# A change to a kernel

A Trainium2 kernel in raw Bass. Each change is traced through the code before it is run; then its result is given, and at the end why.

## The inputs

From the reference program:

~~~python
kernel_name = 'mk_seq_postln_d2_jaxref_r8_a6da7d'
~~~

The reference program's inputs, by name, type and shape:

~~~text
L0_attn_x: float32 [8, 512, 128]
L0_attn_w_qkv: float32 [384, 128]
L0_attn_w_fc: float32 [128, 128]
L0_attn_b_fc: float32 [128]
L0_attn_gamma: float32 [128]
L0_attn_beta: float32 [128]
L0_ffn_ln1_scale: float32 [128]
L0_ffn_ln1_shift: float32 [128]
L0_ffn_wq: float32 [128, 128]
L0_ffn_wk: float32 [128, 128]
L0_ffn_wv: float32 [128, 128]
L0_ffn_wo: float32 [128, 128]
L0_ffn_bo: float32 [128]
L0_ffn_ln2_scale: float32 [128]
L0_ffn_ln2_shift: float32 [128]
L0_ffn_gate_w: float32 [128, 8]
L0_ffn_w1: float32 [8, 128, 256]
L0_ffn_w2: float32 [8, 128, 256]
L0_ffn_w3: float32 [8, 256, 128]
L1_attn_Wq: float32 [128, 128]
L1_attn_Wk: float32 [128, 128]
L1_attn_Wv: float32 [128, 128]
L1_attn_Wr: float32 [128, 128]
L1_attn_u_bias: float32 [16, 8]
L1_attn_v_bias: float32 [16, 8]
L1_ffn_U1: float32 [128, 32]
L1_ffn_V1: float32 [32, 512]
L1_ffn_b1: float32 [512]
L1_ffn_U2: float32 [512, 32]
L1_ffn_V2: float32 [32, 128]
L1_ffn_b2: float32 [128]
~~~

## The kernel

This version passes the check below. Parts that the changes do not touch are left out, as marked.

~~~python
from contextlib import ExitStack
import concourse.bass as bass
from concourse import mybir
F32 = mybir.dt.float32
BF16 = mybir.dt.bfloat16
U32 = mybir.dt.uint32
F32R = mybir.dt.float32r
ACT = mybir.ActivationFunctionType
ALU = mybir.AluOpType
AX_X = mybir.AxisListType.X
P = 128
NB = 8
L = 512
NT = L // P
H = 16
DH = 8
G = 4
# ... lines 18 to 23 left out
NE = 8
# ... lines 25 to 31 left out
TG = G * NT
# ... lines 33 to 35 left out
class Chain:
    def __init__(self, eng, sem, n, per):
        self.eng, self.sem, self.n, self.per, self.k = eng, sem, n, per, 0
    def step(self, ins):
        self.k += 1
        ins.then_inc(self.sem, 1)
        self.eng.wait_ge(self.sem, self.n * self.per + self.k)
    def done(self):
        assert self.k == self.per, (self.k, self.per)
class Semaphores:
    def __init__(self, nc, earlier=None):
        self.nc, self.all = nc, []
        self.earlier = earlier
# ... lines 49 to 51 left out
    def block(self, ctx):
        if self.earlier is not None:
            self.nc.clear_and_free_semaphores(self.earlier.all)
        return ctx.enter_context(self.nc.Block())
# ... lines 56 to 58 left out
def row_on_all(v, width=P):
    return bass.AP(tensor=v.tensor, offset=v.offset, ap=[[0, P], [1, width]])
class Norm:
    def __init__(self, ctx, nc, sems, name):
        self.stats = ctx.enter_context(nc.sbuf_tensor(name + "_stats", [P, NT, 6], F32))
        self.mv = ctx.enter_context(nc.sbuf_tensor(name + "_mv", [P, NT, 2], F32))
        self.rstd = ctx.enter_context(nc.sbuf_tensor(name + "_rstd", [P, NT], F32))
        self.var_eps = ctx.enter_context(nc.sbuf_tensor(name + "_var_eps", [P, NT], F32))
        self.consts = ctx.enter_context(nc.sbuf_tensor(name + "_consts", [P, 2, NT], F32))
        self.consts_set = sems.new(name + "_consts_set")
        self.eps_added = sems.new(name + "_eps_added")
        self.passes = sems.new(name + "_passes")
        self.stats_ready = sems.new(name + "_stats_ready")
        self.var_ready = sems.new(name + "_var_ready")
        self.rstd_ready = sems.new(name + "_rstd_ready")
    def moments(self, dve, x, count):
        for t in range(NT):
            last = dve.bn_stats(self.stats[:, t, :], x[:, t, :])
        last.then_inc(self.stats_ready, 1)
        dve.wait_ge(self.stats_ready, count)
        dve.sem_inc(self.passes, 1)
        for t in range(NT):
            last = dve.bn_aggr(self.mv[:, t, :], self.stats[:, t, :])
        last.then_inc(self.var_ready, 1)
    def root(self, pool, count):
        pool.wait_ge(self.var_ready, count)
        pool.tensor_tensor(self.var_eps[:, :], self.mv[:, :, 1], self.consts[:, 0, :], ALU.add)\
            .then_inc(self.eps_added, 1)
        pool.wait_ge(self.eps_added, count)
        pool.tensor_tensor(self.rstd[:, :], self.var_eps[:, :], self.consts[:, 1, :], ALU.pow)\
            .then_inc(self.rstd_ready, 1)
    def constants(self, pool):
        pool.memset(self.consts[:, 0, :], EPS).then_inc(self.consts_set, 1)
        pool.memset(self.consts[:, 1, :], -0.5).then_inc(self.consts_set, 1)
        pool.wait_ge(self.consts_set, 2)
    def apply(self, dve, out, x, count):
        dve.wait_ge(self.rstd_ready, count)
        for t in range(NT):
            last = dve.tensor_scalar(out[:, t, :], x[:, t, :], self.mv[:, t, 0:1], self.rstd[:, t:t + 1],
                                     ALU.subtract, ALU.mult)
# ... lines 99 to 104 stand in the diff
        def sem(name):
            return sems.new("a_" + name)
        wqkv = sb("wqkv", [P, 3, P])
        wfc = sb("wfc", [P, P])
        ident = sb("ident", [P, P])
# ... lines 110 to 118 stand in the diff
        xsum = sb("xsum", [P, 2])
        vsum = sb("vsum", [P, P])
        mx = sb("mx", [P, NT])
# ... lines 122 to 318 stand in the diff
    with ExitStack() as ctx:
        def sb(nm, shape, dt=F32):
            return ctx.enter_context(nc.sbuf_tensor(f"{name}_{nm}", shape, dt))
        def sem(nm):
            return sems.new(f"{name}_{nm}")
        w = sb("w", [P, NC + 1, P])
        sc = sb("scale", [P, 2])
        bias = sb("bias", [P, NC])
        ident = sb("ident", [P, P])
        z = sb("z", [P, 2, NT, P])
        zT = sb("zT", [P, L])
        part1 = sb("part1", [P, 2, NC, L], BF16)
        part2 = sb("part2", [P, 2, NC, L], BF16)
        part3 = sb("part3", [P, 2, NC, L], BF16)
        rest1 = sb("rest1", [P, NC, L])
        v9 = sb("v9", [P, 2, NT, H * VW])
        ps_zT = ctx.enter_context(nc.psum_tensor(f"{name}_ps_zT", [P, L], F32))
        ps_c = [ctx.enter_context(nc.psum_tensor(f"{name}_ps_c{c}", [P, L], F32)) for c in range(NC)]
        ps_v = ctx.enter_context(nc.psum_tensor(f"{name}_ps_v", [P, NT * P], F32))
        if positions is not None:
            w_rT, r_in, r_stack = positions
            wr = sb("wr", [P, P])
            r = sb("r", [P, 2, L])
            r_part = [sb(f"r_part{i}", [P, 2, L], BF16) for i in range(3)]
            r_rest = sb("r_rest", [P, 2, L])
            ps_r = ctx.enter_context(nc.psum_tensor(f"{name}_ps_r", [P, 2, L], F32))
            r_loaded = sem("r_loaded")
            r_ps = sem("r_ps")
            r_split = sem("r_split")
            r_stored = sem("r_stored")
        consts = sem("consts")
# ... lines 350 to 353 left out
        v_ps = sem("v_ps")
# ... lines 355 to 360 left out
        stored = [sem("stored0"), sem("stored1")]
# ... lines 362 to 364 left out
        n_const = 16 * (NC + 2 + (2 if scale is not None else 0) + sum(b is not None for b in biases))
# ... lines 366 to 370 left out
        def term_stores(eng, n, s, c, signal):
            parts = (part1, part2, part3)
            for t, which in enumerate(tables[c]):
                dst = stacks_out[c][n, DH * t:DH * t + DH, :, :].rearrange("d h n -> h d n")
                eng.dma_start(dst, parts[which][:, s, c, :]).then_inc(signal, 16)
        @block.sync
        def _(sp):
            for c in range(NC + 1):
                sp.dma_start(w[:, c, :], w_in[c]).then_inc(consts, 16)
            sp.dma_start(ident[:, :], ident_in).then_inc(consts, 16)
            if scale is not None:
                sp.dma_start(sc[:, 0:1], scale.rearrange("(d o) -> d o", o=1)).then_inc(consts, 16)
                sp.dma_start(sc[:, 1:2], shift.rearrange("(d o) -> d o", o=1)).then_inc(consts, 16)
            for c in range(NC):
                if biases[c] is not None:
                    sp.dma_start(bias[:, c:c + 1], biases[c].rearrange("(d o) -> d o", o=1)).then_inc(consts, 16)
            for s in range(2):
                sp.dma_start(z[:, s, :, :], z_in[s]).then_inc(z_loaded[s], 16)
                sp.sem_inc(stored[s], STORES)
                sp.sem_inc(v_stored[s], 16)
# ... lines 391 to 393 left out
            with sp.Fori(0, NB // 2) as it:
                for s in range(2):
# ... lines 396 to 400 left out
                    for c in range(NSP):
                        sp.wait_ge(part3_ready, NC * (n + 1) + c + 1)
                        term_stores(sp, n, s, c, stored[s])
            for s in range(2):
                sp.wait_ge(stored[s], STORES * (NB // 2 + 1))
# ... lines 406 to 408 left out
        def _(pool):
            for c in range(NC):
                if biases[c] is None:
                    pool.memset(bias[:, c:c + 1], 0.0).then_inc(ones_set, 1)
            pool.memset(v9[:, :, :, :], 1.0).then_inc(ones_set, 1)
            pool.sem_inc(pool_slots, 2)
# ... lines 415 to 419 left out
            with pool.Fori(0, NB // 2) as it:
                for s in range(2):
# ... lines 422 to 425 left out
                    pool.sem_inc(pool_slots, 1)
# ... lines 427 to 429 left out
        def _(pe):
# ... lines 431 to 436 left out
            with pe.Fori(0, NB // 2) as it:
                for s in range(2):
                    n = 2 * it + s
                    pe.wait_ge(z_loaded[s], 16 * it + 16)
                    for t in range(NT):
                        last = pe.transpose(ps_zT[:, t * P:(t + 1) * P], z[:, s, t, :], ident[:, :])
# ... lines 443 to 447 left out
                    for t in range(NT):
                        last = pe.matmul(ps_v[:, t * P:(t + 1) * P], zT[:, t * P:(t + 1) * P], w[:, NC, :],
                                         start=True, stop=True)
                    last.then_inc(v_ps, 1)
        @block.scalar
        def _(act):
            act.wait_ge(consts, n_const)
            act.wait_ge(ones_set, n_set)
            with act.Fori(0, NB // 2) as it:
                for s in range(2):
                    n = 2 * it + s
                    act.wait_ge(zT_ps, n + 1)
                    if scale is not None:
                        act.activation(zT[:, :], ps_zT[:, :], ACT.Identity, bias=sc[:, 1:2], scale=sc[:, 0:1])\
                            .then_inc(zT_sb, 1)
                    else:
                        act.activation(zT[:, :], ps_zT[:, :], ACT.Copy).then_inc(zT_sb, 1)
                    act.wait_ge(stored[s], STORES * (it + 1))
                    act.wait_ge(pool_slots, n + 1)
                    for c in range(NC):
                        act.wait_ge(c_ps, NC * n + c + 1)
                        act.activation(part1[:, s, c, :], ps_c[c][:, :], ACT.Identity, bias=bias[:, c:c + 1])\
                            .then_inc(part1_ready, 1)
                    act.wait_ge(v_ps, n + 1)
                    act.wait_ge(v_stored[s], 16 * (it + 1))
                    act.activation(v9[:, s, :, :].rearrange("p t (h v) -> p (t h) v", v=VW)[:, :, 0:DH],
                                   ps_v[:, :].rearrange("p (g d) -> p g d", d=DH), ACT.Copy).then_inc(v_sb, 1)
                    for c in range(NC):
                        act.wait_ge(rest1_ready, NC * (n + 1) + c + 1)
                        act.activation(part2[:, s, c, :], rest1[:, c, :], ACT.Copy).then_inc(part2_ready, 1)
        @block.vector
        def _(dve):
            dve.sem_inc(rest1_ready, NC)
            dve.sem_inc(part3_ready, NC)
            if positions is not None:
# ... lines 483 to 485 left out
                dve.tensor_tensor(r_rest[:, :, :], ps_r[:, :, :], r_part[0][:, :, :], ALU.subtract)\
# ... lines 487 to 490 left out
                dve.tensor_tensor(r_rest[:, :, :], r_rest[:, :, :], r_part[1][:, :, :], ALU.subtract)\
# ... lines 492 to 496 left out
            with dve.Fori(0, NB // 2) as it:
                for s in range(2):
                    n = 2 * it + s
                    dve.wait_ge(part3_ready, NC * (n + 1))
                    for c in range(NC):
                        dve.wait_ge(part1_ready, NC * n + c + 1)
                        dve.scalar_tensor_tensor(out=rest1[:, c, :], in0=ps_c[c][:, :], scalar=bias[:, c:c + 1],
# ... lines 504 to 509 left out
def phase_causal(nc, sems, qk_stacks, v9_in, mask_in, ident_in, ctx_out):
    SCALE = DH ** -0.5
# ... lines 512 to 517 left out
    BANKS = 3
    SLOTS = 8
    AHEAD = 3
# ... lines 521 to 523 left out
    NR = len(ROW_FILLS)
    LOWEST = -3.0e38
    AT = 256
# ... lines 527 to 529 left out
    with ExitStack() as ctx:
        def sb(name, shape, dt=F32):
            return ctx.enter_context(nc.sbuf_tensor("c_" + name, shape, dt))
        def sem(name):
            return sems.new("c_" + name)
        def bank(name, shape):
            return ctx.enter_context(nc.psum_tensor("c_" + name, shape, F32))
# ... lines 537 to 540 left out
        ident = sb("ident", [P, P])
# ... lines 542 to 544 left out
        mx = sb("mx", [P, 2, G * NT])
        mrow = sb("mrow", [G * NT, 2, 2, P], BF16)
        probs = sb("probs", [P, 2, 2, 1280])
# ... lines 548 to 552 left out
        consts = sem("consts")
# ... lines 554 to 557 left out
        max_ready = sem("max_ready")
# ... lines 559 to 563 left out
        exp_done = sem("exp_done")
# ... lines 565 to 568 left out
        stored = [sem("stored0"), sem("stored1")]
        marks = sem("marks")
# ... lines 571 to 585 left out
        def steps(step, eng):
            with eng.Fori(0, ROUNDS - 1) as it:
                for s in range(SLOTS):
                    step(it, s, SLOTS)
            for s in range(SLOTS):
                step(ROUNDS - 1, s, SLOTS - 1 - s)
        @block.sync
        def _(sp):
            def step(it, s, left):
                n = SLOTS * it + s
                if left >= 2:
                    sp.wait_ge(m_split, n + 3)
                    load_maxima(sp, (s + 2) % SLOTS)
                sp.wait_ge(out_sb, n + 2)
                for b in range(NT):
                    for e in range(2):
                        at = 32 * (NT - 1 - b if e else b)
                        sp.dma_start(ctx_out.rearrange("n (e p) r i -> n e r p i", e=2)[n, e][:, :, b * P:(b + 1) * P],
                                     osb[at:at + VW, s % 2, :, e, :])\
                            .then_inc(stored[s % 2], 16)
# ... lines 606 to 610 left out
            sp.dma_start(ident[:, :], ident_in).then_inc(consts, 16)
            for s in range(2):
                sp.sem_inc(stored[s], 2 * STORES)
# ... lines 614 to 620 left out
            for s in range(2):
                sp.wait_ge(stored[s], STORES * (NI // 2 + 2))
        @block.tensor
        def _(pe):
            def row_tiles(n, s, p, t, turned=False):
                ps = ps_rows[(NR * p + t) % 2]
# ... lines 627 to 649 left out
            def turn_maxima(n, s):
                pe.wait_ge(max_ready, n + 1)
                return pe.transpose(ps_rows[1][0:G * NT, 0, AT:AT + P], mx[:, s % 2, :], ident[:, :])
            def key_tiles(n, s, p, f):
                e, c = FILLS[f]
                ps = ps_keys[f % BANKS]
                at = slice(ROWS * e, ROWS * e + SK + 2)
                pe.wait_ge(exp_done, NF * (2 * n + p) + f + 1)
# ... lines 658 to 674 left out
            def step(it, s, left):
                n = SLOTS * it + s
                s1, s2, s3, s4 = ((s + i) % SLOTS for i in (1, 2, AHEAD, AHEAD + 1))
                for p in range(2):
# ... lines 679 to 684 left out
                    elif left == 2 and p == 1:
                        pe.wait_ge(max_read, 2 * NR * (n + AHEAD) + 2)
# ... lines 687 to 692 left out
                    else:
                        nxt = (n + 1, s1, 0)
                        if left >= AHEAD + 1:
                            pe.wait_ge(loaded[s4], LOADS * (it + (s + AHEAD + 1) // SLOTS + 1))
# ... lines 697 to 703 left out
                    if p == 0:
                        pe.wait_ge(out_sb, n + 1)
                        pe.sem_inc(marks, 1)
# ... lines 707 to 715 left out
            pe.wait_ge(loaded[AHEAD], LOADS)
# ... lines 717 to 722 left out
        def _(act):
            def exponentials(n, p, f):
                e, c = FILLS[f]
                width = sum(WIDTH[j] for j in KEYS[c])
                at = OFF[KEYS[c][0]]
                act.wait_ge(keys_ps, NF * (2 * n + p) + f + 1)
                act.activation(probs[:, p, e, at:at + width], ps_keys[f % BANKS][:, 0:width], ACT.Exp, scale=SCALE)\
                    .then_inc(exp_done, 1)
# ... lines 731 to 735 left out
            def step(it, s, left):
                n = SLOTS * it + s
                for p in range(2):
                    act.wait_ge(pair_done, 2 * n + p + 1)
                    for f in range(NF):
                        exponentials(n, p, f)
                        if p == 0 and f == 1:
                            take(n - 1, s - 1, SLOTS // 2 * it + (s - 1) // 2)
# ... lines 744 to 756 left out
            def step(it, s, left):
                n = SLOTS * it + s
                for p in range(2):
                    for c in range(len(KEYS)):
                        keep(n, p, c)
                    if p == 0 and left >= FIRST:
                        load(pool, n + FIRST, (s + FIRST) % SLOTS)
# ... lines 764 to 769 left out
        def _(dve):
            def maxima(n, s, p, t, turned=False):
                dve.wait_ge(rows_ps, 2 * NR * n + NR * p + t + 1)
                ps = ps_rows[(NR * p + t) % 2]
# ... lines 774 to 790 left out
            def split_maxima(n, s):
                turned = ps_rows[1][0:G * NT, 0, AT:AT + P]
# ... lines 793 to 829 left out
def phase_merge(nc, sems, ctx_in, x_in, w_in, b_in, ident_in, base_out, z_out, name):
    with ExitStack() as ctx:
        def sb(nm, shape, dt=F32):
            return ctx.enter_context(nc.sbuf_tensor(f"{name}_{nm}", shape, dt))
        def sem(nm):
            return sems.new(f"{name}_{nm}")
        SETS = 3
        w = sb("w", [P, P])
        bo = sb("bo", [P, P])
        ident = sb("ident", [P, P])
# ... lines 840 to 843 left out
        xb = sb("xb", [P, NB, NT, P])
# ... lines 845 to 850 left out
        norm = Norm(ctx, nc, sems, name + "_norm")
        ps = [ctx.enter_context(nc.psum_tensor(f"{name}_ps{i}", [P, L], F32)) for i in range(SETS)]
# ... lines 853 to 855 left out
        ident_loaded = sem("ident_loaded")
        den_loaded = sem("den_loaded")
        num_loaded = [sem(f"num_loaded{n}") for n in range(NB)]
        x_loaded = [sem(f"x_loaded{n}") for n in range(NB)]
# ... lines 860 to 864 left out
        a_ps = sem("a_ps")
# ... lines 866 to 871 left out
        stored = sem("stored")
# ... lines 873 to 887 left out
        def _(act):
# ... lines 889 to 895 left out
            for n in range(NB):
                act.wait_ge(xa_ready, n + 1)
                act.wait_ge(minus_ready, n + 1)
                for t in range(NT):
                    last = act.activation(z[:, n, t, :], xa[:, n, t, :], ACT.Identity, bias=minus[:, n, t:t + 1],
                                          scale=norm.rstd[:, t:t + 1])
                last.then_inc(z_ready, 1)
        @block.gpsimd
        def _(pool):
# ... lines 905 to 908 left out
            AHEAD = 3
# ... lines 910 to 981 left out
def phase_experts(nc, sems, z_in, base_in, scale, shift, gate_in, w1_in, w2_in, w3_in, iota_in, ident_in,
                  weights_out, x_out):
    with ExitStack() as ctx:
        def sb(name, shape, dt=F32):
            return ctx.enter_context(nc.sbuf_tensor("e_" + name, shape, dt))
        def sem(name):
            return sems.new("e_" + name)
# ... lines 989 to 995 left out
        sc = sb("scale", [P, 2])
        ident = sb("ident", [P, P])
# ... lines 998 to 1002 left out
        scores = sb("scores", [P, NT, NE])
# ... lines 1004 to 1018 left out
        norm = Norm(ctx, nc, sems, "e_norm")
        ps_t = ctx.enter_context(nc.psum_tensor("e_ps_t", [P, L], F32))
        ps_s = ctx.enter_context(nc.psum_tensor("e_ps_s", [P, 512], F32))
# ... lines 1022 to 1024 left out
        consts = sem("consts")
# ... lines 1026 to 1037 left out
        s_ps = sem("scores_ps")
# ... lines 1039 to 1043 left out
        marks = sem("marks")
        a_ps = sem("a_ps")
# ... lines 1046 to 1055 left out
        stored = [sem("stored0"), sem("stored1")]
        n_const = 16 * 5
        block = sems.block(ctx)
        def steps(step, eng):
            for s in range(2):
                step(0, s, s == 0, True)
            with eng.Fori(0, NB // 2 - 2) as it:
                for s in range(2):
                    step(it + 1, s, False, True)
            for s in range(2):
                step(NB // 2 - 1, s, False, s == 0)
# ... lines 1067 to 1082 left out
            def step(it, s, first, ahead):
                n = 2 * it + s
                sp.wait_ge(zT_ps, n + 1)
                load_z((n + 2) % NB, s)
                if ahead:
                    spread_weights(n + 1, 1 - s)
                if not first:
                    sp.wait_ge(acc_ready, n)
                    load_base((n + 1) % NB, 1 - s)
                if not first:
                    store(n - 1, 1 - s)
# ... lines 1094 to 1121 left out
            def step(it, s, first, ahead):
                n = 2 * it + s
                for e in range(NE):
                    if e == 0 and ahead:
                        low_tokens(n + 1, 1 - s)
                    if e == 3 and not first:
                        norm.root(pool, n)
# ... lines 1129 to 1218 left out
            def step(it, s, first, ahead):
                n = 2 * it + s
                for e in range(NE):
                    if e + 2 < NE or ahead:
                        activate(NE * n + e + 2)
                    if e == 0 and ahead:
                        turn(n + 1, 1 - s)
                    if e == 0 and not first:
                        take_sums(n - 1, 1 - s)
                    if e == 1 and ahead:
                        weigh(n + 1)
# ... lines 1230 to 1238 left out
        def _(dve):
            def best(n):
                chain = Chain(dve, best_chain, n, 2)
# ... lines 1242 to 1249 left out
            def weights(n):
                chain = Chain(dve, weight_chain, n, 3)
# ... lines 1252 to 1331 left out
def phase_last(nc, sems, x_in, u1T_in, v1_in, b1_in, u2_in, v2_in, b2_in, ident_in, out):
    KF = FF // P
    assert KF * RANK == P
    with ExitStack() as ctx:
        def sb(name, shape, dt=F32):
            return ctx.enter_context(nc.sbuf_tensor("f_" + name, shape, dt))
        def sem(name):
            return sems.new("f_" + name)
# ... lines 1340 to 1346 left out
        ident = sb("ident", [P, P])
        x = sb("x", [P, 2, NT, P])
        xb = sb("xb", [P, NB, NT, P])
        xT = sb("xT", [P, 2, L])
        hT = sb("hT", [P, KF, L])
        qT = sb("qT", [P, L])
        t1 = sb("t1", [P, 2, NT, P])
        y = sb("y", [P, 2, NT, P])
        norm = Norm(ctx, nc, sems, "f_norm")
        ps_xT = ctx.enter_context(nc.psum_tensor("f_ps_xT", [P, L], F32))
        ps_h = [ctx.enter_context(nc.psum_tensor(f"f_ps_h{i}", [P, L], F32)) for i in range(KF)]
        ps_q = ctx.enter_context(nc.psum_tensor("f_ps_q", [P, L], F32))
        ps_y = ctx.enter_context(nc.psum_tensor("f_ps_y", [P, L], F32))
        consts = sem("consts")
        loaded = [sem("loaded0"), sem("loaded1")]
        xT_ps = sem("xT_ps")
        xT_sb = sem("xT_sb")
# ... lines 1364 to 1367 left out
        q_ps = sem("q_ps")
        q_sb = sem("q_sb")
# ... lines 1370 to 1373 left out
        stored = [sem("stored0"), sem("stored1")]
        N_CONST = 16 * (6 + KF)
        block = sems.block(ctx)
        def steps(step, eng):
            with eng.Fori(0, NB // 2 - 1) as it:
                for s in range(2):
                    step(it, s, 2)
            for s in range(2):
                step(NB // 2 - 1, s, 1 - s)
# ... lines 1383 to 1418 left out
            def step(it, s, left):
                n = 2 * it + s
                if left >= 2:
                    add_b2(n + 2, s)
                norm.root(pool, n + 1)
# ... lines 1424 to 1446 left out
            def step(it, s, left):
                n = 2 * it + s
                if left >= 1:
                    hidden(n + 1, 1 - s)
                if left >= 2:
                    turn(n + 2, s, it + 2)
                pe.wait_ge(q_sb, n + 1)
                pe.wait_ge(y_read, n + 1)
                for t in range(NT):
                    last = pe.matmul(ps_y[:, t * P:(t + 1) * P], qT[:, t * P:(t + 1) * P], v2[:, :],
                                     start=True, stop=True)
                last.then_inc(y_ps, 1)
                if left >= 1:
                    reduced(n + 1)
# ... lines 1461 to 1482 left out
            def turned(n, s):
                dve.wait_ge(xT_ps, n + 1)
                dve.tensor_copy(xT[:, s, :], ps_xT[:, :]).then_inc(xT_sb, 1)
# ... lines 1486 to 1488 left out
            def step(it, s, left):
                n = 2 * it + s
                if left >= 2:
                    turned(n + 2, s)
                dve.wait_ge(y_ps, n + 1)
                dve.wait_ge(xb_ready, n + 1)
                dve.tensor_tensor(t1[:, s, :, :], ps_y[:, :].rearrange("p (t d) -> p t d", t=NT),
                                  xb[:, n, :, :], ALU.add).then_inc(y_read, 1)
                if left >= 1:
                    copy_reduced(n + 1)
                dve.wait_ge(y_read, n + 2)
                norm.moments(dve, t1[:, s, :, :], n + 1)
                dve.wait_ge(stored[s], 16 * (it + 1))
                norm.apply(dve, y[:, s, :, :], t1[:, s, :, :], n + 1).then_inc(out_ready, 1)
# ... lines 1503 to 1509 left out
def phase_relative(nc, sems, qu_stacks, qv_stacks, k_stacks, v9_in, r_stack, ident_in, skew_dram, ctx_out):
    SCALE = DH ** -0.5
    BANK = 512
    NBK = -(-CW // BANK)
    BANKS = 3
# ... lines 1515 to 1518 left out
    with ExitStack() as ctx:
        def sb(name, shape, dt=F32):
            return ctx.enter_context(nc.sbuf_tensor("r_" + name, shape, dt))
        def sem(name):
            return sems.new("r_" + name)
        def bank(name):
            return ctx.enter_context(nc.psum_tensor("r_" + name, [P, 512], F32))
# ... lines 1526 to 1530 left out
        ident = sb("ident", [P, P])
        wide = sb("wide", [P, 2, 2, CW])
        shifted = sb("shifted", [P, 2, TG, L])
        mx = sb("mx", [P, TG])
        probs = sb("probs", [P, 2, NT, L])
# ... lines 1536 to 1540 left out
        consts = sem("consts")
# ... lines 1542 to 1551 left out
        marks = sem("marks")
# ... lines 1553 to 1555 left out
        exp_done = sem("exp_done")
        head_done = sem("head_done")
        out_sb = sem("out_sb")
        stored = sem("stored")
        block = sems.block(ctx)
        def steps(step, eng):
            for j in range(STEP):
                step(0, j, j == 0, 4)
            with eng.Fori(1, NB - 1) as it:
                for j in range(STEP):
                    step(it, j, False, 4)
            for j in range(STEP):
                step(NB - 1, j, False, STEP - 1 - j)
# ... lines 1569 to 1769 left out
            def step(it, j, first, left):
                n, s = STEP * it + j, j % 2
                for u in range(TG):
                    if u % HT == 0:
                        dve.wait_ge(skewed[s][u // HT], 16 * uses(it, j))
                    dve.wait_ge(ac_ps, TG * n + u + 1)
                    dve.sem_inc(marks, 1)
                    dve.tensor_tensor_reduce(out=shifted[:, s, u, :], in0=ps_ac[u % 2][:, :],
                                             in1=shifted[:, s, u, :], scale=1.0, scalar=LOWEST,
                                             op0=ALU.add, op1=ALU.max, accum_out=mx[:, u:u + 1])\
                        .then_inc(ac_used, 1)
                    take_maximum(n, s, u)
# ... lines 1782 to 1798 left out
    x1, z1, base, z2, x2, x3 = (dram(name, tokens) for name in ("x1", "z1", "base", "z2", "x2", "x3"))
# ... lines 1800 to 1806 left out
    sems = Semaphores(nc)
    phase_attention(nc, sems, x, w_qkvT, w_fcT, b_fc, gamma, beta, ident, x1, z1)
    sems = Semaphores(nc, sems)
    phase_project(nc, sems, z1, ln1_scale, ln1_shift, [wq, wk, wv], [None, None], [TERMS_Q, TERMS_K], ident,
                  stacks[0:2], v9[0], "b", (rel_wrT, positions, r_stack))
    sems = Semaphores(nc, sems)
    phase_causal(nc, sems, qk_stacks, v9[0], mask, ident, sums[0])
    sems = Semaphores(nc, sems)
    phase_merge(nc, sems, sums[0], x1, wo, bo, ident, base, z2, "m")
    sems = Semaphores(nc, sems)
    phase_experts(nc, sems, z2, base, ln2_scale, ln2_shift, gate_w, w1, w2, w3, iota, ident, weights, x2)
    sems = Semaphores(nc, sems)
    phase_project(nc, sems, x2, None, None, [rel_wqT, rel_wqT, rel_wkT, rel_wvT], [u_bias, v_bias, None],
                  [TERMS_Q, TERMS_Q, TERMS_K], ident, stacks[2:5], v9[1], "d")
    sems = Semaphores(nc, sems)
    phase_relative(nc, sems, stacks[2], stacks[3], stacks[4], v9[1], r_stack, ident, skew, sums[1])
    sems = Semaphores(nc, sems)
    phase_merge(nc, sems, sums[1], x2, ident, None, ident, None, x3, "n")
    sems = Semaphores(nc, sems)
# ... lines 1826 to 1881 left out
~~~

## The check

Each version is built for the chip and then run in the instruction-level simulator with its race detector on. The run must end, and the outputs must be finite and agree with the reference within bounds. A version can fail by a data race, a semaphore race, a deadlock, NaN or inf, wrong values, a read of memory that it has not written, or a refusal by the build. The simulator fills memory that was never written with NaN and refuses most reads of bytes that still belong to an earlier tile. The race detector takes semaphore waits and drains, with what follows from them, as order. Queue order serves between TensorE's matmuls and transposes, except in the row-tile case below; on another engine it does not order a compute instruction's write after an earlier compute instruction's read, whatever the distance. It also counts as data races, when nothing orders them, two engines on one PSUM bank and 32-partition quadrant, reads included; two matmuls from different row tiles of one tiling mode into one bank and quadrant; and two Pool instructions in which different Q7 cores both read or both write the same 16 partitions, the cores being counted from each operand's start partition. A wait on an engine's compute instruction covers its earlier compute instructions. Most reads of SBUF or PSUM bytes last written under another tensor's name are refused, padding included.

## Change 1, to the kernel above

~~~diff
--- before.py
+++ after.py
@@ -99,6 +99,7 @@
         return last
 def phase_attention(nc, sems, x_in, w_qkvT, w_fcT, b_fc, gamma, beta, ident_in, x1_out, z1_out):
     SCALE = P ** -0.5
+    CHAIN = 4
     with ExitStack() as ctx:
         def sb(name, shape, dt=F32):
             return ctx.enter_context(nc.sbuf_tensor("a_" + name, shape, dt))
@@ -110,9 +111,9 @@
         bfc = sb("bfc", [P, P])
         gam = sb("gam", [P, P])
         bet = sb("bet", [P, P])
-        x = sb("x", [P, 2, NT, P])
-        xb = sb("xb", [P, 2, NT, P])
-        xbeta = sb("xbeta", [P, 2, NT, P])
+        x = sb("x", [P, NB, NT, P])
+        xb = sb("xb", [P, NB, NT, P])
+        xbeta = sb("xbeta", [P, NB, NT, P])
         xT = sb("xT", [P, L])
         qT = sb("qT", [P, 2, L])
         kT = sb("kT", [P, 2, L])
@@ -122,197 +123,257 @@
         negm = sb("negm", [P, NT])
         rowsum = sb("rowsum", [P, NT])
         rinv = sb("rinv", [P, NT])
-        attsum = sb("attsum", [P, 2, NT])
-        probs = sb("probs", [P, 2, NT, L])
-        att = sb("att", [P, 2, L])
+        attsum = sb("attsum", [P, NT])
+        probs = sb("probs", [P, NT, L])
         h = sb("h", [P, NT, P])
         h2 = sb("h2", [P, NT, P])
-        x1 = sb("x1", [P, 2, NT, P])
-        z1 = sb("z1", [P, 2, NT, P])
+        x1 = sb("x1", [P, NB, NT, P])
+        z1 = sb("z1", [P, NB, NT, P])
+        factor = sb("factor", [P, 2, NT])
         norm = Norm(ctx, nc, sems, "a_norm")
-        ps = [ctx.enter_context(nc.psum_tensor(f"a_ps{i}", [P, 512], F32)) for i in range(8)]
-        consts = sem("consts")
-        x_in_s = [sem("x_loaded0"), sem("x_loaded1")]
-        x_free = sem("x_free")
+        norm2 = Norm(ctx, nc, sems, "a_norm2")
+        ps_xT, ps_q, ps_k, ps_fc, *ps_s = [ctx.enter_context(nc.psum_tensor(f"a_ps{i}", [P, 512], F32))
+                                          for i in range(8)]
+        x_loaded = [sem(f"x_loaded{n}") for n in range(NB)]
+        ident_loaded = sem("ident_loaded")
+        wqkv_loaded = sem("wqkv_loaded")
+        wfc_loaded = sem("wfc_loaded")
+        bfc_loaded = sem("bfc_loaded")
+        gam_loaded = sem("gam_loaded")
+        bet_loaded = sem("bet_loaded")
         xb_ready = sem("xb_ready")
+        xbeta_ready = sem("xbeta_ready")
         xT_ps = sem("xT_ps")
         xT_sb = sem("xT_sb")
-        qk_ps = sem("qk_ps")
+        q_ps = sem("q_ps")
+        k_ps = sem("k_ps")
         v_ps = sem("v_ps")
         q_sb = sem("q_sb")
         k_sb = sem("k_sb")
         vsum_sb = sem("vsum_sb")
         s_ps = sem("scores_ps")
         negm_ready = sem("negm_ready")
-        p_sb = sem("probs_sb")
-        rinv_ready = sem("rinv_ready")
-        att_done = sem("att_done")
+        exp_done = sem("exp_done")
         fc_ps = sem("fc_ps")
-        fc_read = sem("fc_read")
+        attsum_ready = sem("attsum_ready")
         chain_s = sem("dve_chain")
         max_ready = sem("max_ready")
-        marks = sem("marks")
         x1_ready = sem("x1_ready")
         z1_ready = sem("z1_ready")
-        stored = [sem("stored0"), sem("stored1")]
+        factor_chain = sem("factor_chain")
+        factor_ready = sem("factor_ready")
+        stored = sem("stored")
         block = sems.block(ctx)
-        def steps(step, eng):
-            with eng.Fori(0, NB // 2 - 1) as it:
-                for s in range(2):
-                    step(it, s, True)
-            for s in range(2):
-                step(NB // 2 - 1, s, s == 0)
         @block.sync
         def _(sp):
-            sp.dma_start(wqkv[:, :, :], w_qkvT.rearrange("d (c e) -> d c e", c=3)).then_inc(consts, 16)
-            sp.dma_start(wfc[:, :], w_fcT).then_inc(consts, 16)
-            sp.dma_start(ident[:, :], ident_in).then_inc(consts, 16)
-            sp.dma_start(bfc[:, :], row_on_all(b_fc)).then_inc(consts, 16)
-            sp.dma_start(gam[:, :], row_on_all(gamma)).then_inc(consts, 16)
-            sp.dma_start(bet[:, :], row_on_all(beta)).then_inc(consts, 16)
-            for s in range(2):
-                sp.dma_start(x[:, s, :, :], x_in[s].rearrange("(t p) d -> p t d", p=P)).then_inc(x_in_s[s], 16)
-            for s in range(2):
-                sp.sem_inc(stored[s], 32)
-            with sp.Fori(0, NB // 2) as it:
-                for s in range(2):
-                    n = 2 * it + s
-                    sp.wait_ge(x_free, n + 1)
-                    sp.dma_start(x[:, s, :, :], x_in[(n + 2) % NB].rearrange("(t p) d -> p t d", p=P))\
-                        .then_inc(x_in_s[s], 16)
-                    sp.wait_ge(x1_ready, n + 1)
-                    sp.dma_start(x1_out[n], x1[:, s, :, :]).then_inc(stored[s], 16)
-                    sp.wait_ge(z1_ready, n + 1)
-                    sp.dma_start(z1_out[n], z1[:, s, :, :]).then_inc(stored[s], 16)
-            for s in range(2):
-                sp.wait_ge(stored[s], 32 * (NB // 2 + 1))
-                sp.wait_ge(x_in_s[s], 16 * (NB // 2 + 1))
+            for n in range(NB):
+                sp.dma_start(x[:, n, :, :], x_in[n].rearrange("(t p) d -> p t d", p=P)).then_inc(x_loaded[n], 16)
+            for n in range(NB):
+                sp.wait_ge(x1_ready, n + 1)
+                sp.dma_start(x1_out[n], x1[:, n, :, :]).then_inc(stored, 16)
+                sp.wait_ge(z1_ready, n + 1)
+                sp.dma_start(z1_out[n], z1[:, n, :, :]).then_inc(stored, 16)
+            sp.wait_ge(stored, 32 * NB)
         @block.gpsimd
         def _(pool):
-            def add_bfc(n, s, loads):
-                pool.wait_ge(x_in_s[s], 16 * loads)
-                pool.tensor_tensor(xb[:, s, :, :], x[:, s, :, :], bfc[:, :].unsqueeze(1).broadcast_to([P, NT, P]),
+            def add_bfc(n):
+                pool.wait_ge(x_loaded[n], 16)
+                pool.tensor_tensor(xb[:, n, :, :], x[:, n, :, :], bfc[:, :].unsqueeze(1).broadcast_to([P, NT, P]),
                                    ALU.add).then_inc(xb_ready, 1)
-            def add_beta(n, s):
-                pool.wait_ge(xT_ps, n + 1)
-                pool.tensor_tensor(xbeta[:, s, :, :], x[:, s, :, :],
-                                   bet[:, :].unsqueeze(1).broadcast_to([P, NT, P]), ALU.add).then_inc(x_free, 1)
-            def step(it, s, ahead):
-                n = 2 * it + s
-                norm.root(pool, 3 * n + 1)
-                if ahead:
-                    add_bfc(n + 1, 1 - s, it + 1 + s)
-                norm.root(pool, 3 * n + 2)
-                norm.root(pool, 3 * n + 3)
-                if ahead:
-                    add_beta(n + 1, 1 - s)
+            def add_beta(n):
+                pool.wait_ge(x_loaded[n], 16)
+                pool.tensor_tensor(xbeta[:, n, :, :], x[:, n, :, :],
+                                   bet[:, :].unsqueeze(1).broadcast_to([P, NT, P]), ALU.add)\
+                    .then_inc(xbeta_ready, 1)
+            def find_factor(n):
+                s = n % 2
+                chain = Chain(pool, factor_chain, n, 3)
+                if n >= 2:
+                    pool.wait_ge(z1_ready, n - 1)
+                pool.wait_ge(norm2.rstd_ready, n + 1)
+                chain.step(pool.tensor_tensor(factor[:, s, :], norm2.rstd[:, :], norm2.rstd[:, :], ALU.mult))
+                chain.step(pool.tensor_tensor(factor[:, s, :], factor[:, s, :], norm2.mv[:, :, 1], ALU.mult))
+                chain.step(pool.tensor_tensor(factor[:, s, :], factor[:, s, :], norm2.consts[:, 0, :], ALU.add))
+                pool.tensor_tensor(factor[:, s, :], factor[:, s, :], norm2.consts[:, 1, :], ALU.pow)\
+                    .then_inc(factor_ready, 1)
+                chain.done()
+            AHEAD = 3
             norm.constants(pool)
-            pool.wait_ge(consts, 96)
-            add_bfc(0, 0, 1)
-            add_beta(0, 0)
-            steps(step, pool)
+            norm2.constants(pool)
+            pool.wait_ge(bfc_loaded, 16)
+            pool.wait_ge(bet_loaded, 16)
+            for n in range(AHEAD):
+                add_bfc(n)
+                add_beta(n)
+            for n in range(NB):
+                norm.root(pool, n + 1)
+                norm2.root(pool, n + 1)
+                find_factor(n)
+                if n + AHEAD < NB:
+                    add_bfc(n + AHEAD)
+                    add_beta(n + AHEAD)
         @block.tensor
         def _(pe):
-            def front(n, s, loads):
-                pe.wait_ge(x_in_s[s], 16 * loads)
+            def transpose(n):
+                pe.wait_ge(x_loaded[n], 16)
+                if n >= 1:
+                    pe.wait_ge(vsum_sb, n)
                 for t in range(NT):
-                    last = pe.transpose(ps[0][:, t * P:(t + 1) * P], x[:, s, t, :], ident[:, :])
+                    last = pe.transpose(ps_xT[:, t * P:(t + 1) * P], x[:, n, t, :], ident[:, :])
                 last.then_inc(xT_ps, 1)
+            def queries(n):
                 pe.wait_ge(xT_sb, n + 1)
-                pe.matmul(ps[1][:, :], wqkv[:, 0, :], xT[:, :], start=True, stop=True).then_inc(qk_ps, 1)
-                pe.matmul(ps[2][:, :], wqkv[:, 1, :], xT[:, :], start=True, stop=True).then_inc(qk_ps, 1)
-            def step(it, s, ahead):
-                n = 2 * it + s
+                if n >= 1:
+                    pe.wait_ge(q_sb, n)
+                pe.matmul(ps_q[:, :], wqkv[:, 0, :], xT[:, :], start=True, stop=True).then_inc(q_ps, 1)
+            def keys(n):
+                if n >= 1:
+                    pe.wait_ge(k_sb, n)
+                pe.matmul(ps_k[:, :], wqkv[:, 1, :], xT[:, :], start=True, stop=True).then_inc(k_ps, 1)
+            def value_sum(n):
+                pe.matmul(ps_xT[:, 0:1], wqkv[:, 2, :], xsum[:, n % 2:n % 2 + 1], start=True, stop=True).then_inc(v_ps, 1)
+            def output_row(n):
+                pe.wait_ge(vsum_sb, n + 1)
+                if n >= 1:
+                    pe.wait_ge(chain_s, CHAIN * (n - 1) + 2)
+                pe.matmul(ps_fc[:, 0:P], vsum[:, :], wfc[:, :], start=True, stop=True).then_inc(fc_ps, 1)
+            def scores(n, i):
                 pe.wait_ge(q_sb, n + 1)
                 pe.wait_ge(k_sb, n + 1)
-                for i in range(NT):
-                    pe.wait_ge(p_sb, NT * n + i + 1)
-                    pe.matmul(ps[4 + i][:, :], qT[:, s, i * P:(i + 1) * P], kT[:, s, :], start=True, stop=True)\
-                        .then_inc(s_ps, 1)
-                if ahead:
-                    front(n + 1, 1 - s, it + 1 + s)
-                pe.wait_ge(fc_read, n + 1)
-                pe.matmul(ps[3][:, 0:1], wqkv[:, 2, :], xsum[:, s:s + 1], start=True, stop=True).then_inc(v_ps, 1)
-                pe.wait_ge(vsum_sb, n + 1)
-                pe.matmul(ps[3][:, P:2 * P], vsum[:, :], wfc[:, :], start=True, stop=True).then_inc(fc_ps, 1)
-            pe.wait_ge(consts, 96)
-            front(0, 0, 1)
-            steps(step, pe)
+                if n >= 1:
+                    pe.wait_ge(exp_done, NT * (n - 1) + i + 1)
+                pe.matmul(ps_s[i][:, :], qT[:, n % 2, i * P:(i + 1) * P], kT[:, n % 2, :], start=True, stop=True)\
+                    .then_inc(s_ps, 1)
+            pe.wait_ge(ident_loaded, 16)
+            transpose(0)
+            pe.wait_ge(wqkv_loaded, 16)
+            queries(0)
+            keys(0)
+            value_sum(0)
+            transpose(1)
+            for i in range(NT):
+                scores(0, i)
+            pe.wait_ge(wfc_loaded, 16)
+            output_row(0)
+            queries(1)
+            keys(1)
+            value_sum(1)
+            for n in range(NB):
+                if n + 2 < NB:
+                    transpose(n + 2)
+                if n + 1 < NB:
+                    scores(n + 1, 0)
+                    scores(n + 1, 1)
+                    output_row(n + 1)
+                if n + 2 < NB:
+                    queries(n + 2)
+                if n + 1 < NB:
+                    scores(n + 1, 2)
+                if n + 2 < NB:
+                    keys(n + 2)
+                    value_sum(n + 2)
+                if n + 1 < NB:
+                    scores(n + 1, 3)
         @block.scalar
         def _(act):
-            def front(n, s):
+            def turned(n):
                 act.wait_ge(xT_ps, n + 1)
-                act.activation(xT[:, :], ps[0][:, :], ACT.Copy, accum_out=xsum[:, s:s + 1]).then_inc(xT_sb, 1)
-                act.wait_ge(qk_ps, 2 * n + 1)
-                act.activation(qT[:, s, :], ps[1][:, :], ACT.Copy).then_inc(q_sb, 1)
-                act.wait_ge(qk_ps, 2 * n + 2)
-                act.activation(kT[:, s, :], ps[2][:, :], ACT.Copy).then_inc(k_sb, 1)
-            def step(it, s, ahead):
-                n = 2 * it + s
+                if n >= 1:
+                    act.wait_ge(k_ps, n)
+                if n >= 2:
+                    act.wait_ge(v_ps, n - 1)
+                act.activation(xT[:, :], ps_xT[:, :], ACT.Copy, accum_out=xsum[:, n % 2:n % 2 + 1])\
+                    .then_inc(xT_sb, 1)
+            def take_operands(n):
+                act.wait_ge(q_ps, n + 1)
+                if n >= 2:
+                    act.wait_ge(s_ps, NT * (n - 1))
+                act.activation(qT[:, n % 2, :], ps_q[:, :], ACT.Copy).then_inc(q_sb, 1)
+                act.wait_ge(k_ps, n + 1)
+                act.activation(kT[:, n % 2, :], ps_k[:, :], ACT.Copy).then_inc(k_sb, 1)
+                act.wait_ge(v_ps, n + 1)
+                if n >= 1:
+                    act.wait_ge(fc_ps, n)
+                act.activation(vsum[:, :], ps_xT[:, 0:1].broadcast_to([P, P]), ACT.Copy).then_inc(vsum_sb, 1)
+            def exponentials(n):
                 for i in range(NT):
                     act.wait_ge(negm_ready, NT * n + i + 1)
-                    act.activation(probs[:, s, i, :], ps[4 + i][:, :], ACT.Exp, bias=negm[:, i:i + 1],
-                                   scale=SCALE, accum_out=rowsum[:, i:i + 1]).then_inc(p_sb, 1)
-                if ahead:
-                    front(n + 1, 1 - s)
-                act.wait_ge(v_ps, n + 1)
-                act.activation(vsum[:, :], ps[3][:, 0:1].broadcast_to([P, P]), ACT.Copy).then_inc(vsum_sb, 1)
-                act.wait_ge(rinv_ready, n + 1)
-                for i in range(NT):
-                    act.wait_ge(att_done, NT * n + i + 1)
-                    act.activation(att[:, i % 2, :], probs[:, s, i, :], ACT.Copy, scale=rinv[:, i:i + 1],
-                                   accum_out=attsum[:, s, i:i + 1]).then_inc(att_done, 1)
-            act.sem_inc(p_sb, NT)
-            act.sem_inc(att_done, 2)
-            front(0, 0)
-            steps(step, act)
+                    act.activation(probs[:, i, :], ps_s[i][:, :], ACT.Exp, bias=negm[:, i:i + 1],
+                                   scale=SCALE, accum_out=rowsum[:, i:i + 1]).then_inc(exp_done, 1)
+            def scale_rows(n):
+                act.wait_ge(x1_ready, n + 1)
+                act.wait_ge(factor_ready, n + 1)
+                for t in range(NT):
+                    last = act.activation(z1[:, n, t, :], x1[:, n, t, :], ACT.Copy,
+                                          scale=factor[:, n % 2, t:t + 1])
+                last.then_inc(z1_ready, 1)
+            act.dma_start(ident[:, :], ident_in).then_inc(ident_loaded, 16)
+            act.dma_start(wqkv[:, :, :], w_qkvT.rearrange("d (c e) -> d c e", c=3)).then_inc(wqkv_loaded, 16)
+            act.dma_start(bfc[:, :], row_on_all(b_fc)).then_inc(bfc_loaded, 16)
+            act.dma_start(bet[:, :], row_on_all(beta)).then_inc(bet_loaded, 16)
+            act.dma_start(wfc[:, :], w_fcT).then_inc(wfc_loaded, 16)
+            act.dma_start(gam[:, :], row_on_all(gamma)).then_inc(gam_loaded, 16)
+            turned(0)
+            take_operands(0)
+            turned(1)
+            exponentials(0)
+            take_operands(1)
+            for n in range(NB):
+                if n + 2 < NB:
+                    turned(n + 2)
+                if n >= 1:
+                    scale_rows(n - 1)
+                if n + 2 < NB:
+                    take_operands(n + 2)
+                if n + 1 < NB:
+                    exponentials(n + 1)
+            scale_rows(NB - 1)
         @block.vector
         def _(dve):
             def maxima(n, i):
                 dve.wait_ge(s_ps, NT * n + i + 1)
-                dve.tensor_reduce(mx[:, i:i + 1], ps[4 + i][:, :], AX_X, ALU.max).then_inc(max_ready, 1)
+                dve.tensor_reduce(mx[:, i:i + 1], ps_s[i][:, :], AX_X, ALU.max).then_inc(max_ready, 1)
                 dve.wait_ge(max_ready, NT * n + i + 1)
                 dve.tensor_scalar(negm[:, i:i + 1], mx[:, i:i + 1], -SCALE, None, ALU.mult)\
                     .then_inc(negm_ready, 1)
-            def sequence(it, s, ahead):
-                n = 2 * it + s
-                chain = Chain(dve, chain_s, n, 4)
-                dve.wait_ge(p_sb, NT * (n + 2))
-                dve.reciprocal(rinv[:, :], rowsum[:, :]).then_inc(rinv_ready, 1)
-                if ahead:
-                    maxima(n + 1, 0)
-                    maxima(n + 1, 1)
+            def sequence(n):
+                chain = Chain(dve, chain_s, n, CHAIN)
+                dve.wait_ge(exp_done, NT * (n + 1))
+                chain.step(dve.reciprocal(rinv[:, :], rowsum[:, :]))
+                dve.tensor_tensor(attsum[:, :], rowsum[:, :], rinv[:, :], ALU.mult).then_inc(attsum_ready, 1)
+                dve.wait_ge(attsum_ready, n + 1)
                 dve.wait_ge(fc_ps, n + 1)
                 dve.wait_ge(xb_ready, n + 1)
-                dve.sem_inc(marks, 1)
-                dve.wait_ge(att_done, NT * (n + 1) + 2)
                 for t in range(NT):
-                    last = dve.scalar_tensor_tensor(out=h[:, t, :], in0=ps[3][:, P:2 * P],
-                                                    scalar=attsum[:, s, t:t + 1], in1=xb[:, s, t, :],
+                    last = dve.scalar_tensor_tensor(out=h[:, t, :], in0=ps_fc[:, 0:P],
+                                                    scalar=attsum[:, t:t + 1], in1=xb[:, n, t, :],
                                                     op0=ALU.mult, op1=ALU.add)
                 chain.step(last)
-                dve.sem_inc(fc_read, 1)
-                norm.moments(dve, h, 3 * n + 1)
-                if ahead:
-                    maxima(n + 1, 2)
-                    maxima(n + 1, 3)
-                chain.step(norm.apply(dve, h2, h, 3 * n + 1))
-                gm = gam[:, :].unsqueeze(1).broadcast_to([P, NT, P])
-                chain.step(dve.tensor_tensor(h[:, :, :], h2[:, :, :], gm, ALU.mult))
-                dve.wait_ge(x_free, n + 1)
-                chain.step(dve.tensor_tensor(h2[:, :, :], h[:, :, :], xbeta[:, s, :, :], ALU.add))
-                norm.moments(dve, h2, 3 * n + 2)
-                dve.wait_ge(stored[s], 32 * it + 32)
-                norm.apply(dve, x1[:, s, :, :], h2, 3 * n + 2).then_inc(x1_ready, 1)
-                dve.wait_ge(x1_ready, n + 1)
-                norm.moments(dve, x1[:, s, :, :], 3 * n + 3)
-                norm.apply(dve, z1[:, s, :, :], x1[:, s, :, :], 3 * n + 3).then_inc(z1_ready, 1)
+                norm.moments(dve, h, n + 1)
+                dve.wait_ge(norm.var_ready, n + 1)
+                for t in range(NT):
+                    last = dve.scalar_tensor_tensor(out=h2[:, t, :], in0=h[:, t, :], scalar=norm.mv[:, t, 0:1],
+                                                    in1=gam[:, :], op0=ALU.subtract, op1=ALU.mult)
+                chain.step(last)
+                dve.wait_ge(xbeta_ready, n + 1)
+                dve.wait_ge(norm.rstd_ready, n + 1)
+                for t in range(NT):
+                    last = dve.scalar_tensor_tensor(out=h[:, t, :], in0=h2[:, t, :], scalar=norm.rstd[:, t:t + 1],
+                                                    in1=xbeta[:, n, t, :], op0=ALU.mult, op1=ALU.add)
+                chain.step(last)
+                if n >= 1:
+                    dve.wait_ge(factor_ready, n)
+                norm2.moments(dve, h, n + 1)
+                if n + 1 < NB:
+                    for i in range(NT):
+                        maxima(n + 1, i)
+                norm2.apply(dve, x1[:, n, :, :], h, n + 1).then_inc(x1_ready, 1)
                 chain.done()
-            dve.sem_inc(fc_read, 1)
-            dve.wait_ge(consts, 96)
             for i in range(NT):
                 maxima(0, i)
-            steps(sequence, dve)
+            dve.wait_ge(gam_loaded, 16)
+            for n in range(NB):
+                sequence(n)
 def phase_project(nc, sems, z_in, scale, shift, w_in, biases, tables, ident_in, stacks_out, v9_out, name,
                   positions=None):
     NC = len(w_in) - 1
~~~

### Trace

1. Hunks in order.
 - Header: adds CHAIN = 4.
 - Buffers: x, xb, xbeta, x1 and z1 go from 2 to NB = 8 slots. probs and attsum lose a slot dimension, att goes, factor [P, 2, NT] and a second Norm come.
 - PSUM: eight banks become ps_xT, ps_q, ps_k, ps_fc and four ps_s.
 - Semaphores: one per x load and per constant load, plus xbeta_ready, q_ps, k_ps, exp_done, attsum_ready, factor_chain and factor_ready. consts, x_in_s, x_free, qk_ps, fc_read, att_done, rinv_ready, p_sb and marks go.
 - SP: eight loads, sixteen stores, no Fori.
 - Pool: add_bfc, add_beta, find_factor, two roots.
 - PE: split pieces, software-pipelined two samples ahead.
 - ACT: turned, take_operands, exponentials, scale_rows and the constant loads.
 - DVE: a fused first norm, with norm2 for x1 only.

2. Space and names. The five large buffers are 8*4*128*4 = 16384 bytes each, 80 KiB together. probs 8 KiB, qT and kT 4 KiB each, h and h2 2 KiB each, xT 2 KiB and the small ones bring it to about 107 KiB, far under the roughly 208 KiB usable. PSUM is eight 2 KiB banks, and `*ps_s` takes the last four. Norm tensors are named a_norm_* and a_norm2_*, with no clash.

3. First writers. x has one DMA and one semaphore per slot. ident, wqkv and wfc are waited for on PE, bfc and bet on Pool, gam on DVE before sequence(0). norm2.consts is set by `norm2.constants(pool)`, which waits for 2. Every DMA increment has a waiter before block end, and `stored` is waited for only at its total, 32*8 = 256. No partial count of mixed DMAs decides anything.

4. ps_xT has three uses: transposes, ACT's copy, then value_sum in column 0. value_sum(n) follows queries(n), which waits `xT_sb, n + 1`, so ACT's read is over. ACT reads column 0 after `v_ps, n + 1`. transpose(n) waits `vsum_sb, n`, the end of that read for n-1. For n = 1 that is vsum_sb 1, for n = 7 it is 7. Bank ordered.

5. Does turned(n) overwrite xT or xsum too early? `k_ps, n` means keys(n-1) is complete, and queries(n-1) precedes it on PE, where matmuls complete in order. The xsum slot was last read by value_sum(n-2), and `v_ps, n - 1` covers it. For n = 2: k_ps 2, v_ps 1. Right.

6. take_operands(n): qT and kT slot n%2 were read by scores(n-2, *), whose last increment makes s_ps 4(n-1), exactly the wait. ps_q is rewritten only after `q_sb, n`, ps_k after `k_sb, n`. vsum is rewritten after `fc_ps, n`, which is output_row(n-1).

7. ps_fc is read by DVE in the second chain step. Steps per sample are reciprocal, h, h2, h: four, matching CHAIN and chain.done. output_row(n) waits 4(n-1)+2; for n = 1 that is 2, for n = 7 it is 26. That is the h step of sample n-1.

8. ps_s[i]: PE writes, DVE reduces, ACT reads after negm_ready, and PE rewrites after `exp_done, 4(n-1)+i+1`. The DVE read precedes the exponential through max_ready and negm_ready. mx and negm of sample n are written only after s_ps, hence after exponential (n-1, i) and the negm before it. probs is never read, and its rewrites follow the same chain.

9. Could exponential(n+1) overwrite rowsum while DVE reads it? maxima(n+1, i) stands in sequence(n) after `attsum_ready, n + 1`, so both readers are done before negm_ready can rise. rinv and attsum are rewritten after waits too: attsum's readers of n-1 end under chain step 2.

10. h and h2 on DVE. Queue order does not cover write after read here. The last reader of h in sample n-1 is norm2.apply, with no DVE wait on x1_ready. The next sample's reciprocal is stepped through the chain, and that wait covers earlier DVE instructions before h is written. h2 is read in step 4 and rewritten in the next step 3, with waits between. Step 4 writes h after step 3, its reader, was waited for.

11. Norm buffers. norm.mv is read by DVE after `norm.var_ready, n + 1`, and rewritten in n+1 after `norm.rstd_ready`, past Pool's var_eps read. norm.stats is rewritten after the same var_ready wait. norm.rstd is rewritten by Pool after var_ready n+2, later than DVE step 4. norm2.mv has another Pool reader, find_factor; DVE waits `factor_ready, n` before norm2.moments of sample n, and the final factor pow follows the chained read of mv. norm2.rstd readers are the chained Pool multiply and DVE apply, the latter covered as in step 10. var_eps rewrites follow rstd_ready in both norms.

12. factor: slot n%2 was read by scale_rows(n-2), which makes z1_ready n-1; find_factor waits `z1_ready, n - 1`. Three chain steps precede the last pow, matching per = 3. All Pool operands start at partition 0 and are in SBUF, so cores keep their own partitions.

13. Deadlock trace, start.
 - Beyond the loads, V0 needs only xT_sb 1, so take(0) finishes, T1 passes, S0 runs, DVE maxima(0) feed exp(0), and O0 gives fc_ps 1.
 - take(1) needs Q1, K1, V1 and fc_ps 1: all reachable.
 - PE loop 0: T2 needs vsum_sb 2; S(1,0) exp_done 1; O1 chain 2, from sequence(0) after exp(0); Q2 xT_sb 3; then K2, V2, S(1,3).
 - take(2) needs v_ps 3 and fc_ps 2, no later exponential. exp(1) needs maxima(1), whose s_ps 8 comes after V2 but needs no take(2).

14. Middle, ACT trip 3: turned(5) needs T5, needing vsum_sb 5 from take(4) in trip 2. scale_rows(2) needs x1_ready 3; sequence(2) includes maxima(3, 3), hence S(3,3) of PE trip 2, which needs exp_done 12, issued in ACT trip 1, and K4, V4. factor_ready 3 needs z1_ready 1 only. take(5) needs O4: chain_s 14 is sequence(3) step 2, needing exp_done 16 from ACT trip 2. No cycle. Last: PE trip 6 issues S(7,*) and O7; O7 waits 26; exp(7) is in ACT trip 6, scale_rows(6) in trip 7, scale_rows(7) after. SP waits x1_ready 8 and z1_ready 8. Pool adds slots 3 to 7 in trips 0 to 4, well ahead of their users.

15. Values. attsum = rowsum * (1/rowsum), the old sum of normalised rows. (h - mean)*gam*rstd + (x + beta) equals the old h2. x1 is h normalised, so its mean is 0 up to rounding and its variance is var*rstd²; (that + EPS)^-0.5 is the third norm's scale, and z1 = x1*factor. Equal to the old result within fp32 rounding.

16. Operand rules: each scalar_tensor_tensor has at most one PSUM tensor, ps_fc, where the Trainium skill's PSUM page allows one for VectorE. SBUF inputs start at partition 0. ACT Copy with a per-partition scale stood in the removed code. Three waits in a row (q_sb, k_sb, exp_done) match the old q_sb, k_sb, p_sb.

17. Weighing. No fault found. The riskiest access is DVE's rewrite of norm2.mv while Pool's find_factor reads it, closed by `dve.wait_ge(factor_ready, n)`; next is ps_xT shared by transpose and value sum, closed by `pe.wait_ge(vsum_sb, n)`. The forecast is a pass.

Verdict before the run: it passes the check (chance of passing: 90 in 100).

### Result

The version passed the check. It also gave the right result on a Trainium2 chip.

## Why change 1 passed

A near version failed with a data race:

~~~text
PsumBankConflict: PSUM bank conflict (core 0): DVE READ(a_ps3) and the earlier PE WRITE(a_ps3) both use PSUM bank 3, partitions 0-31, and nothing orders them: the earlier instruction is PE instruction #19 and engine DVE is only synchronized with PE instructions through #16.
Prior Instruction I-308 :  PE Matmult out=[dt.float32@a_ps3_set+384:[[512, 128], [1, 1]]] in=[dt.float32@a_xsum_set+1:[[2, 128], [1, 1]], dt.float32@a_wqkv_set+256:[[384, 128], [1, 128]]] start_tensor_calc=True stop_tensor_calc=True tile_size=(128, 128) tile_position=(0, 0)  update:S[a_v_ps]++1
[cut]
~~~

From that version to this one:

~~~diff
--- before.py
+++ after.py
@@ -133,5 +133,5 @@
         norm = Norm(ctx, nc, sems, "a_norm")
         norm2 = Norm(ctx, nc, sems, "a_norm2")
-        ps_xT, ps_q, ps_k, ps_v, *ps_s = [ctx.enter_context(nc.psum_tensor(f"a_ps{i}", [P, 512], F32))
+        ps_xT, ps_q, ps_k, ps_fc, *ps_s = [ctx.enter_context(nc.psum_tensor(f"a_ps{i}", [P, 512], F32))
                                           for i in range(8)]
         x_loaded = [sem(f"x_loaded{n}") for n in range(NB)]
@@ -165,8 +165,4 @@
         stored = sem("stored")
         block = sems.block(ctx)
-        def v_at(n):
-            return ps_v[:, 256 * (n % 2) + P:256 * (n % 2) + P + 1]
-        def fc_at(n):
-            return ps_v[:, 256 * (n % 2):256 * (n % 2) + P]
         @block.sync
         def _(sp):
@@ -222,5 +218,5 @@
                 pe.wait_ge(x_loaded[n], 16)
                 if n >= 1:
-                    pe.wait_ge(xT_sb, n)
+                    pe.wait_ge(vsum_sb, n)
                 for t in range(NT):
                     last = pe.transpose(ps_xT[:, t * P:(t + 1) * P], x[:, n, t, :], ident[:, :])
@@ -236,12 +232,10 @@
                 pe.matmul(ps_k[:, :], wqkv[:, 1, :], xT[:, :], start=True, stop=True).then_inc(k_ps, 1)
             def value_sum(n):
-                if n >= 2:
-                    pe.wait_ge(vsum_sb, n - 1)
-                pe.matmul(v_at(n), wqkv[:, 2, :], xsum[:, n % 2:n % 2 + 1], start=True, stop=True).then_inc(v_ps, 1)
+                pe.matmul(ps_xT[:, 0:1], wqkv[:, 2, :], xsum[:, n % 2:n % 2 + 1], start=True, stop=True).then_inc(v_ps, 1)
             def output_row(n):
                 pe.wait_ge(vsum_sb, n + 1)
-                if n >= 2:
-                    pe.wait_ge(chain_s, CHAIN * (n - 2) + 2)
-                pe.matmul(fc_at(n), vsum[:, :], wfc[:, :], start=True, stop=True).then_inc(fc_ps, 1)
+                if n >= 1:
+                    pe.wait_ge(chain_s, CHAIN * (n - 1) + 2)
+                pe.matmul(ps_fc[:, 0:P], vsum[:, :], wfc[:, :], start=True, stop=True).then_inc(fc_ps, 1)
             def scores(n, i):
                 pe.wait_ge(q_sb, n + 1)
@@ -301,5 +295,5 @@
                 if n >= 1:
                     act.wait_ge(fc_ps, n)
-                act.activation(vsum[:, :], v_at(n).broadcast_to([P, P]), ACT.Copy).then_inc(vsum_sb, 1)
+                act.activation(vsum[:, :], ps_xT[:, 0:1].broadcast_to([P, P]), ACT.Copy).then_inc(vsum_sb, 1)
             def exponentials(n):
                 for i in range(NT):
@@ -352,5 +346,5 @@
                 dve.wait_ge(xb_ready, n + 1)
                 for t in range(NT):
-                    last = dve.scalar_tensor_tensor(out=h[:, t, :], in0=fc_at(n),
+                    last = dve.scalar_tensor_tensor(out=h[:, t, :], in0=ps_fc[:, 0:P],
                                                     scalar=attsum[:, t:t + 1], in1=xb[:, n, t, :],
                                                     op0=ALU.mult, op1=ALU.add)
~~~

The place most exposed is bank `a_ps3`, which DVE reads in the `h` step. Here it holds only `ps_fc`. Its sole writer, `output_row(n)`, waits `pe.wait_ge(chain_s, CHAIN * (n - 1) + 2)`, which DVE meets once the previous sample's `h` step is complete. The value sum goes to `ps_xT[:, 0:1]`, and `transpose(n)` waits `vsum_sb, n` before reusing that bank.

In the near version, `v_at(n)` and `fc_at(n)` shared `ps_v`. Counting PE instructions, `output_row(0)` is #16 and `value_sum(1)` is #19. The message's column 384 is 256 + 128, which is `v_at(1)`. DVE, reading `fc_at(0)`, had waited `fc_ps` 1, which covers only #16. Nothing ordered #19 with that read: `value_sum` waited for DVE nowhere, and different columns do not help.

The rule comes from the message and the PSUM skill page: two engines may not access one bank and quadrant together, whatever the columns. The near version's `output_row(n)` also waited only for sample n - 2's read, so `output_row(1)` was likely exposed to the same conflict; the message does not name that pair. The near version on a chip: not run.

The trace in hindsight. The forecast was right. Step 7 decided it: `ps_fc` is rewritten only after the previous sample's `h` step, with wait values 2 for n = 1 and 26 for n = 7. Step 4 closes the bank that now carries the value sum. Step 14 has one false phrase, "factor_ready 3 needs z1_ready 1 only": `find_factor(2)` also waits `norm2.rstd_ready` 3. That wait is met through Pool's preceding `norm2.root` and `sequence(2)`, so no cycle follows. The trace left no doubt open; the run agrees with its deadlock walk and with the algebra of step 15.

To carry over. When matmul outputs are moved into halves of one PSUM bank to run a sample ahead, check that every PE write to the bank, the small ones included, is ordered with the other engine's reads of any column in that bank and quadrant: the write waits for the read, or the read waits for the write.
